# A change to a kernel

A Trainium2 kernel in raw Bass. Each change is traced through the code before it is run; then its result is given, and at the end why.

## The inputs

The reference program's inputs, by name, type and shape:

~~~text
x: float32 [8, 256, 256]
ctx_768: float32 [8, 120, 192]
L0_attn_in_proj_weight: float32 [768, 256]
L0_attn_in_proj_bias: float32 [768]
L0_attn_out_proj_weight: float32 [256, 256]
L0_attn_out_proj_bias: float32 [256]
L0_xattn_Wq: float32 [256, 256]
L0_xattn_bq: float32 [256]
L0_xattn_Wk: float32 [192, 256]
L0_xattn_bk: float32 [256]
L0_xattn_Wv: float32 [192, 256]
L0_xattn_bv: float32 [256]
L0_ffn_gate_w: float32 [256, 8]
L0_ffn_w1: float32 [8, 256, 1024]
L0_ffn_b1: float32 [8, 1024]
L0_ffn_w2: float32 [8, 1024, 256]
L0_ffn_b2: float32 [8, 256]
L1_attn_qw: float32 [256, 256]
L1_attn_kw: float32 [256, 256]
L1_attn_vw: float32 [256, 256]
L1_attn_ow: float32 [256, 256]
L1_xattn_w_q: float32 [256, 256]
L1_xattn_b_q: float32 [256]
L1_xattn_w_k: float32 [192, 256]
L1_xattn_b_k: float32 [256]
L1_xattn_w_v: float32 [192, 256]
L1_xattn_b_v: float32 [256]
L1_xattn_w_o: float32 [256, 256]
L1_xattn_b_o: float32 [256]
L1_ffn_gate_w: float32 [32, 256]
L1_ffn_w_gate_up: float32 [32, 256, 256]
L1_ffn_w_down: float32 [32, 128, 256]
L1_ffn_shared_w_gate_up: float32 [256, 256]
L1_ffn_shared_w_down: float32 [128, 256]
L2_attn_Wq: float32 [256, 256]
L2_attn_bq: float32 [256]
L2_attn_Wkd: float32 [256, 128]
L2_attn_bkd: float32 [128]
L2_attn_Wku: float32 [64, 512]
L2_attn_bku: float32 [512]
L2_attn_Wo: float32 [256, 256]
L2_attn_bo: float32 [256]
L2_xattn_W_d2v: float32 [256, 192]
L2_xattn_b_d2v: float32 [256]
L2_xattn_W_img: float32 [256, 256]
L2_xattn_b_img: float32 [256]
L2_xattn_W_txt: float32 [256, 256]
L2_xattn_b_txt: float32 [256]
L2_xattn_W_att0: float32 [128, 256]
L2_xattn_b_att0: float32 [128]
L2_xattn_W_att1: float32 [128, 256]
L2_xattn_b_att1: float32 [128]
L2_xattn_W_f1: float32 [1024, 512]
L2_xattn_b_f1: float32 [1024]
L2_xattn_W_f2: float32 [256, 1024]
L2_xattn_b_f2: float32 [256]
L2_ffn_Wq: float32 [512, 256]
L2_ffn_keys: float32 [4, 128, 2, 64]
L2_ffn_down_embed: float32 [4096, 256]
L2_ffn_up_embed: float32 [4096, 256]
L2_ffn_Wg: float32 [1024, 256]
L2_ffn_Wu: float32 [1024, 256]
L2_ffn_Wd: float32 [256, 1024]
L3_attn_in_proj_w: float32 [256, 512]
L3_attn_in_proj_b: float32 [512]
L3_attn_conv_w: float32 [256, 1, 3]
L3_attn_conv_b: float32 [256]
L3_attn_logit_a: float32 [256]
L3_attn_ssm_b: float32 [256]
L3_attn_ssm_c: float32 [256]
L3_attn_ssm_d: float32 [256]
L3_attn_out_proj_w: float32 [256, 256]
L3_attn_out_proj_b: float32 [256]
L3_attn_ln_w: float32 [256]
L3_attn_ln_b: float32 [256]
L3_xattn_Wq: float32 [256, 512]
L3_xattn_Wk: float32 [192, 512]
L3_xattn_Wv: float32 [192, 512]
L3_xattn_Wo: float32 [512, 256]
L3_xattn_bo: float32 [256]
L3_ffn_w1: float32 [256, 1024]
L3_ffn_b1: float32 [1024]
L3_ffn_w2: float32 [1024, 256]
L3_ffn_b2: float32 [256]
~~~

## The kernel

This version passes the check below. Parts that the changes do not touch are left out, as marked.

~~~python
import numpy as np
import concourse.bass as bass
from concourse import mybir
from contextlib import ExitStack
F32 = mybir.dt.float32
BF16 = mybir.dt.bfloat16
I32 = mybir.dt.int32
U32 = mybir.dt.uint32
ALU = mybir.AluOpType
ACT = mybir.ActivationFunctionType
AX = mybir.AxisListType
P = 128
B, SEQ, D = 8, 256, 256
T = B * SEQ
CTX, DC = 120, 192
DH = D // P
# ... lines 17 to 21 left out
        self.sem = handle
        self.base = 0
    def at(self, done, step=0, per=1):
        return self.base + step * per + done
class Chain:
    def __init__(self, eng, counts, step=0, per=0):
        self.eng, self.counts, self.step, self.per, self.n = eng, counts, step, per, 0
    def __call__(self, ins):
        self.n += 1
        ins.then_inc(self.counts.sem, 1)
        self.eng.wait_ge(self.counts.sem, self.counts.at(self.n, self.step, self.per))
def columns(*fields):
    at, out = 0, {}
# ... lines 35 to 39 left out
PACK = {
# ... lines 41 to 56 left out
    "L3x": columns(("wq", 2 * 512), ("wk", 2 * 512), ("wv", 2 * 512), ("wo", 4 * 256), ("bo", 2)),
}
CONST, CONST_N = columns(("ident", P), ("mean", P), ("cos", SEQ), ("sin", SEQ), ("eps", 1))
CONSTB, CONSTB_N = columns(("mask_same", P), ("mask_causal", P), ("mask_later", P), ("before", P), ("ones", P),
                           ("one", P))
HEADS16 = {
    "L0a": dict(kv="x", keys="same", mix=True),
    "L1a": dict(kv="x", keys="causal", rope=True),
    "L1x": dict(kv="c", keys="cross"),
    "L2a": dict(kv="lat", keys="causal"),
}
ATTENTION = {
    "L0x": dict(nkc=120, heads=1, hd=256, kv="c"),
# ... lines 70 to 78 stand in the diff
           "raised", "rounded", "floored", "shifts", "decay", "padded", "scanned", "gated", "summed", "bit_max",
           "bit_gmax", "bit_q", "bit_mm", "bit_lin", "fused", "fused_out", "qh_ready", "row_ready", "put",
           "x_even", "x_odd", "y_even", "y_odd", "y_done", "got_even", "got_odd", "got_head0", "got_head1",
           "got_head2", "got_head3", "zeroed", "filled", "ticked", "routed", "centred", "used", "dotted", *(f"tile{t}" for t in range(16)),
# ... lines 83 to 93 stand in the diff
CH = 512
NCH = T // CH
class Norm:
    def __init__(self, nc, c, name, y, ctx, out=None, fed=False):
        def sb(nm, shape):
            return ctx.enter_context(nc.sbuf_tensor(f"{name}_{nm}", shape, F32))
        self.fed = fed
        self.nc, self.c, self.y, self.out = nc, c, y, c.xT if out is None else out
        self.d2 = sb("d2", [P, 2, DH, CH])
        self.r, self.r2, self.t = sb("root", [P, 2, CH]), sb("square", [P, 2, CH]), sb("newton", [P, 2, CH])
    def cols(self, t, n):
        return t[:, :, n * CH:(n + 1) * CH]
# ... lines 106 to 108 left out
        s, nc, ps = self.c.sig, self.nc, self.c.psum
# ... lines 110 to 128 left out
    def act(self, act):
        s, nc, ps = self.c.sig, self.nc, self.c.psum
        nc.scalar.preload_act_table_set("natural_log_exp_and_others")
        for i in range(NCH + 1):
# ... lines 133 to 139 left out
            if n >= 0:
# ... lines 141 to 144 left out
                nc.scalar.activation(root, ps[:, self.banks(n)[1], :], ACT.Ln, bias=self.c.eps).then_inc(s["ln_ready"].sem, 1)
# ... lines 146 to 150 left out
        s, nc, ps = self.c.sig, self.nc, self.c.psum
        V = nc.vector
# ... lines 153 to 191 left out
def attention_stage(nc, c, name):
    a = ATTENTION[name]
    s = c.sig
    heads, hd, nkc, kv = a["heads"], a["hd"], a["nkc"], a["kv"]
    DV = heads * hd
    CT = DV // P
    wide = hd > P
    HB = 1 if wide else max(hd, 32)
    G = CT if wide else heads * HB // P
    PERG = 1 if wide else P // HB
    NH = 1 if wide else 2
    U = heads // NH
    mask = a.get("mask")
    causal = mask == "mask_causal"
    same = mask == "mask_same"
    mix = a.get("mix")
    rope = a.get("rope")
    ctx_keys = kv == "c"
    KTOK = CTX if ctx_keys else SEQ
    VT = 1 if ctx_keys else 2
    KN = CTX if ctx_keys else P
    KR = {"x": (P, P), "c": (P, DC - P), "lat": (64,)}[kv]
    KCH, KCHN = (B * CTX // 2, 2) if ctx_keys else (CH, NCH)
    w = c.w[name]
    bias = "bq" in w
    out_bias = "bo" in w
    out_proj = "wo" in w
    scale = float(hd) ** -0.5
    UP = 2 * U
    first = (0, P) if causal else (0, nkc)
    width = (P, nkc) if causal else (nkc, nkc)
    SC = first[1] + width[1]
    def tiles(qt):
        if same:
            return [(0, qt)]
        if causal:
            return [(kt * P, kt) for kt in range(qt + 1)]
        return [(0, 0)]
    def blocks():
        for i in range(NH):
            slot = 0
            for qt in range(2):
                for col, vt in tiles(qt):
                    yield i, qt, col, vt, slot
                    slot += 1
    NS = max(b[4] for b in blocks()) + 1
    def head_rows(u, i):
        h = u * 2 + i
        return h, h // PERG, slice(HB * (h % PERG), HB * (h % PERG) + HB)
    with ExitStack() as ctx:
        def sb(nm, shape, dt=F32, where=ctx):
            return where.enter_context(nc.sbuf_tensor(f"{name}_{nm}", shape, dt))
        Q = sb("Q", [P, G, T])
        K = sb("K", [P, G, B * KTOK])
        V = sb("V", [P, B * VT, DV])
        ps = c.psum
# ... lines 248 to 250 left out
        with ExitStack() as part:
            lat = sb("lat", [64, 1, T], F32, part) if kv == "lat" else None
            l2 = sb("l2", [64, 2, 2, CH], F32, part) if kv == "lat" else None
            R = sb("R", [P, G, CH], F32, part) if rope else None
# ... lines 255 to 258 left out
            with nc.Block() as block:
# ... lines 260 to 277 left out
                        e.then_inc(s["permuted"].sem, 1)
# ... lines 279 to 283 left out
                                pool.wait_ge(s["rope_mul"].sem, s["rope_mul"].at(r + 1, n, 2))
                                o = buf[:, :, bass.ds(n * CH, CH)]
                                nc.gpsimd.tensor_tensor(o, o, R[:, :, :], ALU.add).then_inc(s["rope_add"].sem, 1)
# ... lines 287 to 290 left out
                        pe.wait_ge(s["permuted"].sem, s["permuted"].at(1))
# ... lines 292 to 294 left out
                                pe.wait_ge(s["rope_mul"].sem, s["rope_mul"].at(r, n, 2))
# ... lines 296 to 298 left out
                                mm.then_inc(s["rope_proj"].sem, 1)
# ... lines 300 to 302 left out
                                pe.wait_ge(s["q_evac"].sem, s["q_evac"].at(g + 1 - G, n, G))
# ... lines 304 to 306 left out
                                pe.wait_ge(s["lat_ready"].sem, s["lat_ready"].at(0, n))
# ... lines 308 to 311 left out
                                mm.then_inc(s["lat_proj"].sem, 1)
                            pe.wait_ge(s["lat_ready"].sem, s["lat_ready"].at(NCH))
                        for n in range(KCHN):
                            for g in range(G):
                                pe.wait_ge(s["k_evac"].sem, s["k_evac"].at(g + 1 - G, n, G))
                                project("wk", ps[:, 4 + g, 0:KCH], ksrc, ktiles, g, n * KCH, KCH).then_inc(s["k_proj"].sem, 1)
                    if rope:
                        pe.wait_ge(s["rope_mul"].sem, s["rope_mul"].at(2 * NCH))
                    else:
                        pe.wait_ge(s["q_evac"].sem, s["q_evac"].at(G * NCH))
# ... lines 322 to 324 left out
                            pe.wait_ge(s["v_evac"].sem, s["v_evac"].at(t - 3))
# ... lines 326 to 328 left out
                        mm.then_inc(s["v_proj"].sem, 1)
                @block.scalar
                def _(act):
                    c.wait_weights(act, name)
                    if not rope:
                        with act.Fori(0, NCH) as n:
                            for g in range(G):
                                act.wait_ge(s["q_proj"].sem, s["q_proj"].at(g + 1, n, G))
                                nc.scalar.activation(Q[:, g, bass.ds(n * CH, CH)], ps[:, g, :], ACT.Identity,
                                                     bias=w["bq"][:, g:g + 1] if bias else 0.0).then_inc(s["q_evac"].sem, 1)
                    if kv == "lat":
                        with act.Fori(0, NCH // 2) as n:
                            for h in range(2):
                                act.wait_ge(s["lat_proj"].sem, s["lat_proj"].at(h + 1, n, 2))
                                for k in range(2):
                                    e = nc.scalar.activation(l2[:, h, k, :], ps[0:64, 4 + k, :], ACT.Gelu,
                                                             bias=w["bkd"][0:64, k:k + 1])
                                e.then_inc(s["lat_gelu"].sem, 1)
                @block.vector
                def _(dve):
                    c.wait_weights(dve, name)
                    if rope:
                        with dve.Fori(0, NCH) as n:
                            for r, buf in enumerate((Q, K)):
                                dve.wait_ge(s["rope_proj"].sem, s["rope_proj"].at(r + 1, n, 2))
                                dve.wait_ge(s["rope_add"].sem, s["rope_add"].at(r, n, 2))
# ... lines 355 to 362 left out
                                e.then_inc(s["rope_mul"].sem, 1)
                    else:
                        if kv == "lat":
                            with dve.Fori(0, NCH // 2) as n:
                                for h in range(2):
                                    dve.wait_ge(s["lat_gelu"].sem, s["lat_gelu"].at(h + 1, n, 2))
                                    nc.vector.tensor_tensor(lat[:, 0, bass.ds((2 * n + h) * CH, CH)], l2[:, h, 0, :], l2[:, h, 1, :],
                                                            ALU.add).then_inc(s["lat_ready"].sem, 1)
                        with dve.Fori(0, KCHN) as n:
                            for g in range(G):
                                dve.wait_ge(s["k_proj"].sem, s["k_proj"].at(g + 1, n, G))
# ... lines 374 to 378 left out
                                e.then_inc(s["k_evac"].sem, 1)
                    for t in range(B * VT):
                        dve.wait_ge(s["v_proj"].sem, s["v_proj"].at(t + 1))
                        if "bv" in w:
                            e = nc.vector.tensor_tensor(V[0:KN, t, :], ps[0:KN, t % 4, 0:DV], w["bv"][0:KN, :], ALU.add)
                        else:
                            e = nc.vector.tensor_copy(V[0:KN, t, :], ps[0:KN, t % 4, 0:DV])
                        e.then_inc(s["v_evac"].sem, 1)
            counts = dict(v_proj=B * VT, v_evac=B * VT, permuted=1 if mix else 0)
            if rope:
                counts.update(rope_proj=2 * NCH, rope_mul=2 * NCH, rope_add=2 * NCH)
            else:
                counts.update(q_proj=G * NCH, q_evac=G * NCH, k_proj=G * KCHN, k_evac=G * KCHN)
            if kv == "lat":
                counts.update(lat_proj=NCH, lat_gelu=NCH, lat_ready=NCH)
# ... lines 394 to 577 stand in the diff
            with nc.Block() as block:
                @block.tensor
                def _(pe):
                    def produce(n):
                        if n >= 2:
                            pe.wait_ge(s["y_ready"].sem, s["y_ready"].at(n - 1))
                        for o in range(DH):
                            for t in range(CT):
                                mm = nc.tensor.matmul(ps[:, 4 + 2 * (n % 2) + o, :], w["wo"][:, t * D + o * P:t * D + o * P + P],
                                                      AT[:, t, n * CH:(n + 1) * CH], start=(t == 0), stop=(t == CT - 1))
                        mm.then_inc(s["out_ready"].sem, 1)
                    norm.pe(pe, produce if out_proj else None)
# ... lines 590 to 593 left out
                def _(dve):
                    link = Chain(dve, s["dve_chain"])
                    def produce(n):
                        cols = slice(n * CH, (n + 1) * CH)
                        if out_proj:
                            dve.wait_ge(s["out_ready"].sem, s["out_ready"].at(n + 1))
# ... lines 600 to 615 left out
def heads_stage(nc, c, name):
    a = HEADS16[name]
    s, w, ps = c.sig, c.w[name], c.psum
    kv, keys, mix, rope = a["kv"], a["keys"], a.get("mix"), a.get("rope")
    ctx_keys = kv == "c"
    KTOK = CTX if ctx_keys else SEQ
    VT = 1 if ctx_keys else 2
    KN = CTX if ctx_keys else P
    KR = {"x": (P, P), "c": (P, DC - P), "lat": (64,)}[kv]
    KCH, KCHN = (B * CTX // 2, 2) if ctx_keys else (CH, NCH)
    bias, out_bias = "bq" in w, "bo" in w
    scale = float(HD) ** -0.5
    NT = T // P
    with ExitStack() as ctx:
        def sb(nm, shape, dt=F32, where=ctx):
            return where.enter_context(nc.sbuf_tensor(f"{name}_{nm}", shape, dt))
        Q = sb("Q", [P, G4, T])
        K = sb("K", [P, G4, B * KTOK])
        V = sb("V", [P, B * VT, HEADS * HP])
        AT = Q
# ... lines 636 to 641 left out
        with ExitStack() as part:
            lat = sb("lat", [64, 1, T], F32, part) if kv == "lat" else None
            l2 = sb("l2", [64, 2, 2, CH], F32, part) if kv == "lat" else None
            R = sb("R", [P, 2, DH, CH], F32, part) if rope else None
            Qc = sb("Qc", [P, DH, T], F32, part)
            Kc = sb("Kc", [P, DH, B * KTOK], F32, part)
# ... lines 648 to 650 left out
            items = [("q", n, CH) for n in range(NCH)], [("k", n, KCH) for n in range(KCHN)]
            if rope:
                items = [x for pair in zip(*items) for x in pair]
            else:
                items = items[0] + items[1]
# ... lines 656 to 658 left out
                    sp.wait_ge(s["rope_add"].sem, s["rope_add"].at(2 * n + (1 if kind == "q" else 2)))
# ... lines 660 to 667 left out
                    sp.wait_ge(s["q_clear"].sem, s["q_clear"].at(n // 2 + 1))
                else:
                    sp.wait_ge(s["k_clear"].sem, s["k_clear"].at(1))
# ... lines 671 to 673 left out
            with nc.Block() as block:
# ... lines 675 to 683 left out
                    sp.wait_ge(s["laid_q"].sem, s["laid_q"].at(64 * NCH))
                    sp.wait_ge(s["laid_k"].sem, s["laid_k"].at(64 * KCHN))
# ... lines 686 to 698 left out
                        e.then_inc(s["permuted"].sem, 1)
                    for n in range(2):
                        nc.gpsimd.memset(Q[:, :, n * T // 2:(n + 1) * T // 2], 0.0).then_inc(s["q_clear"].sem, 1)
                    pads = V[:, :, :].rearrange("p t (h d) -> p t h d", d=HP)
                    nc.gpsimd.memset(pads[:, :, :, HD:HD + 1], 1.0)
                    nc.gpsimd.memset(pads[:, :, :, HD + 1:HP], 0.0).then_inc(s["padded_v"].sem, 1)
# ... lines 705 to 707 left out
                                pool.wait_ge(s["rope_mul"].sem, s["rope_mul"].at(r + 1, n, 2))
                                nc.gpsimd.tensor_tensor(buf[:, :, n * CH:(n + 1) * CH], buf[:, :, n * CH:(n + 1) * CH], R[:, r, :, :], ALU.add)\
                                    .then_inc(s["rope_add"].sem, 1)
# ... lines 711 to 714 left out
                        pe.wait_ge(s["permuted"].sem, s["permuted"].at(1))
# ... lines 716 to 719 left out
                                    pe.wait_ge(s["rope_mul"].sem, s["rope_mul"].at(2 * n + r - 1))
# ... lines 721 to 723 left out
                                mm.then_inc(s["rope_proj"].sem, 1)
# ... lines 725 to 729 left out
                                    pe.wait_ge(s["q_evac"].sem, s["q_evac"].at(i - 3))
# ... lines 731 to 733 left out
                                pe.wait_ge(s["lat_ready"].sem, s["lat_ready"].at(0, n))
# ... lines 735 to 738 left out
                                mm.then_inc(s["lat_proj"].sem, 1)
                            pe.wait_ge(s["lat_ready"].sem, s["lat_ready"].at(NCH))
# ... lines 741 to 744 left out
                                    pe.wait_ge(s["k_evac"].sem, s["k_evac"].at(i - 3))
                                project("wk", ps[:, 4 + i % 4, 0:KCH], ksrc, ktiles, g, n * KCH, KCH).then_inc(s["k_proj"].sem, 1)
                    if rope:
                        pe.wait_ge(s["rope_mul"].sem, s["rope_mul"].at(2 * NCH - 1))
                    else:
                        pe.wait_ge(s["q_evac"].sem, s["q_evac"].at(DH * NCH))
# ... lines 751 to 753 left out
                            pe.wait_ge(s["v_evac"].sem, s["v_evac"].at(t - 3))
# ... lines 755 to 757 left out
                        mm.then_inc(s["v_proj"].sem, 1)
                @block.scalar
                def _(act):
                    c.wait_weights(act, name)
                    if not rope:
                        for n in range(NCH):
                            for g in range(DH):
                                i = DH * n + g
                                act.wait_ge(s["q_proj"].sem, s["q_proj"].at(i + 1))
                                nc.scalar.activation(Qc[:, g, n * CH:(n + 1) * CH], ps[:, i % 4, :], ACT.Identity,
                                                     bias=w["bq"][:, g:g + 1] if bias else 0.0).then_inc(s["q_evac"].sem, 1)
                    def latent():
                        for n in range(NCH):
                            act.wait_ge(s["lat_proj"].sem, s["lat_proj"].at(n + 1))
                            for k in range(2):
                                e = nc.scalar.activation(l2[:, n % 2, k, :], ps[0:64, 4 + k, :], ACT.Gelu,
                                                         bias=w["bkd"][0:64, k:k + 1])
                            e.then_inc(s["lat_gelu"].sem, 1)
# ... lines 776 to 780 left out
                    nc.vector.memset(K[:, :, :], -1.0).then_inc(s["k_clear"].sem, 1)
# ... lines 782 to 786 left out
                                dve.wait_ge(s["rope_proj"].sem, s["rope_proj"].at(r + 1, n, 2))
                                if n:
                                    dve.wait_ge(s["rope_add"].sem, s["rope_add"].at(2 * n + r - 1))
                                nc.vector.tensor_tensor(halves(buf[:, :, n * CH:(n + 1) * CH]), halves(ps[:, 4 * r:4 * r + DH, :]), cos, ALU.mult)
                                nc.vector.tensor_tensor(halves(R[:, r, :, :]), halves(ps[:, 4 * r + DH:4 * r + 2 * DH, :]), sin, ALU.mult)\
                                    .then_inc(s["rope_mul"].sem, 1)
# ... lines 793 to 795 left out
                                dve.wait_ge(s["lat_gelu"].sem, s["lat_gelu"].at(n + 1))
                                nc.vector.tensor_tensor(lat[:, 0, n * CH:(n + 1) * CH], l2[:, n % 2, 0, :], l2[:, n % 2, 1, :],
                                                        ALU.add).then_inc(s["lat_ready"].sem, 1)
# ... lines 799 to 801 left out
                                dve.wait_ge(s["k_proj"].sem, s["k_proj"].at(i + 1))
                                nc.vector.tensor_scalar(Kc[:, g, n * KCH:(n + 1) * KCH], ps[:, 4 + i % 4, 0:KCH], w["bk"][:, g:g + 1], None,
                                                        ALU.add).then_inc(s["k_evac"].sem, 1)
                    dve.wait_ge(s["padded_v"].sem, s["padded_v"].at(1))
                    for t in range(B * VT):
                        dve.wait_ge(s["v_proj"].sem, s["v_proj"].at(t + 1))
# ... lines 808 to 813 left out
                        e.then_inc(s["v_evac"].sem, 1)
# ... lines 815 to 834 left out
        NU = len(units)
# ... lines 836 to 861 left out
            MC = sb("MC", [P, 2, 4, HEADS * HP], F32, part)
# ... lines 863 to 890 left out
                            mm.then_inc(s["sc_done"].sem, 1)
                        else:
                            pe.wait_ge(s["mx_done"].sem, s["mx_done"].at((k + 1) * per_chunk))
# ... lines 894 to 897 left out
                            mm.then_inc(s["mt_done"].sem, 1)
                @block.vector
                def _(dve):
                    nc.vector.memset(MC[:, :, :, :], 0.0).then_inc(s["dve_chain"].sem, 1)
# ... lines 902 to 950 left out
                    def scores(u):
                        x, g = units[u]
                        if u:
                            pe.wait_ge(s["ex_done"].sem, s["ex_done"].at(u))
                        if mask_t:
                            mask_banks(0, mask_t)
                        for k0, kn, q0, qn, col in key_pairs(x):
                            for h in range(4):
                                mm = nc.tensor.matmul(ps[0:kn, h, col:col + qn], K[rows_of[h], g, k0:k0 + kn],
                                                      Q[rows_of[h], g, q0:q0 + qn], start=not mask_t, stop=True,
                                                      skip_group_check=True)
                        mm.then_inc(s["st_done"].sem, 1)
                    def values(u):
                        x, g = units[u]
                        pe.wait_ge(s["ex_done"].sem, s["ex_done"].at(u + 1))
                        if u >= 2:
                            pe.wait_ge(s["av_free"].sem, s["av_free"].at(u - 1))
                        for n, (k0, kn, q0, qn, col) in enumerate(key_pairs(x)):
                            vt = k0 // KN
                            o0 = n * P if keys == "causal" else col
                            for h in range(4):
                                hh = 4 * g + h
                                mm = nc.tensor.matmul(ps[rows_of[h], 4 + u % 2, o0:o0 + qn], V[0:kn, vt, hh * HP:(hh + 1) * HP],
                                                      PT[0:kn, u % 2, h, col:col + qn],
                                                      start=(n == 0 or keys != "causal"), stop=(n == 1 or keys != "causal"),
                                                      skip_group_check=True)
                        mm.then_inc(s["av_done"].sem, 1)
# ... lines 978 to 1054 left out
def moe_top1_stage(nc, c, ins):
    name = "L0f"
    s, w, ps = c.sig, c.w[name], c.psum
    E, F = 8, 1024
    FT = F // P
# ... lines 1060 to 1062 left out
    TILES = T // TILE + E - 1
# ... lines 1064 to 1066 left out
        def sb(nm, shape, dt=F32, where=ctx):
            return where.enter_context(nc.sbuf_tensor(f"{name}_{nm}", shape, dt))
# ... lines 1069 to 1208 left out
            def loop(eng, tile):
                with eng.Fori(0, TILES // 2) as n:
                    for k in range(2):
                        tile(n, k, False)
                tile(TILES // 2, 0, True)
# ... lines 1214 to 1245 left out
                    def turn(n, k):
                        pe.wait_ge(s[x_in[k % 2]].sem, s[x_in[k % 2]].at(16 * (k // 2 + 1), n, 16))
                        for q in range(TQ):
                            for j in range(DH):
                                mm = nc.tensor.transpose(ps[:, 4, j * TILE + q * P:j * TILE + q * P + P],
                                                         xe[:, k % 2, q, j * P:(j + 1) * P], c.ident)
                        mm.then_inc(s["turned"].sem, 1)
# ... lines 1253 to 1347 left out
def fixed_ffn_stage(nc, c, ins):
# ... lines 1349 to 1351 left out
    FT = F // P
    with ExitStack() as ctx:
        def sb(nm, shape, dt=F32):
            return ctx.enter_context(nc.sbuf_tensor(f"{name}_{nm}", shape, dt))
# ... lines 1356 to 1360 left out
        VL = 5
# ... lines 1362 to 1452 left out
def ssm_stage(nc, c, ins):
    name = "L3a"
    s, w, ps = c.sig, c.w[name], c.psum
    with ExitStack() as ctx:
        Y = ctx.enter_context(nc.sbuf_tensor(f"{name}_Y", [P, DH, T], F32))
        work = ctx.enter_context(ExitStack())
        def sb(nm, shape, dt=F32):
            return work.enter_context(nc.sbuf_tensor(f"{name}_{nm}", shape, dt))
# ... lines 1461 to 1467 left out
        VL = SCAN + 1
        def loop(eng, body):
            with eng.Fori(0, B // 2 - 1) as n:
                for h in range(2):
                    body(2 * n + h, h, True)
            for h in range(2):
                body(B - 2 + h, h, h == 0)
# ... lines 1475 to 1486 left out
                def body(b, h, more):
                    if more:
                        pe.wait_ge(s["q_evac"].sem, s["q_evac"].at(2, b, 2))
                        pe.wait_ge(s["k_evac"].sem, s["k_evac"].at(2, b, 2))
                        project_in(b + 1)
                    pe.wait_ge(s["normed"].sem, s["normed"].at(2, b, 2))
                    for o in range(DH):
                        for j in range(DH):
                            mm = nc.tensor.matmul(ps[:, 4 + h, o * SEQ:(o + 1) * SEQ], w["out"][:, j * D + o * P:j * D + o * P + P],
                                                  G[:, h, j, :], start=(j == 0), stop=(j == DH - 1))
                    mm.then_inc(s["out_ready"].sem, 1)
# ... lines 1498 to 1511 left out
                def body(b, h, more):
                    if more:
                        act.wait_ge(s["normed"].sem, s["normed"].at(0, b, 2))
                        evacuate(b + 1, 1 - h)
                    for k in range(2):
                        act.wait_ge(s["scanned"].sem, s["scanned"].at(k + 1, b, 2))
                        nc.scalar.activation(Z[:, h, k, :], Z[:, h, k, :], ACT.Silu).then_inc(s["gated"].sem, 1)
# ... lines 1519 to 1540 left out
                def body(b, h, more):
                    link = Chain(dve, s["dve_chain"], b, VL)
                    if more:
                        scan(b + 1, 1 - h, link)
                    for k in range(2):
                        dve.wait_ge(s["gated"].sem, s["gated"].at(k + 1, b, 2))
                        dve.wait_ge(s["k_evac"].sem, s["k_evac"].at(k + 1, b, 2))
                        nc.vector.tensor_tensor(G[:, h, k, :], U[:, h, k, :], Z[:, h, k, :], ALU.mult).then_inc(s["normed"].sem, 1)
                    dve.wait_ge(s["out_ready"].sem, s["out_ready"].at(1, b))
                    for k in range(2):
                        e = nc.vector.scalar_tensor_tensor(Y[:, k, bass.ds(b * SEQ, SEQ)], ps[:, 4 + h, k * SEQ:(k + 1) * SEQ],
                                                           w["bout"][:, k:k + 1], c.xT[:, k, bass.ds(b * SEQ, SEQ)], ALU.add, ALU.add)
                    link(e)
                    assert link.n == 1 + (SCAN if more else 0), link.n
# ... lines 1555 to 1592 left out
def bitnet_stage(nc, c, ins):
# ... lines 1594 to 1599 left out
    FT = F // P
    order = list(BITNET)
    with ExitStack() as ctx:
        def sb(nm, shape, dt=F32, where=ctx):
            return where.enter_context(nc.sbuf_tensor(f"{name}_{nm}", shape, dt))
# ... lines 1605 to 1753 left out
        with ExitStack() as part:
# ... lines 1755 to 1761 left out
            def turn(k, n, a, h):
                return s[k].at(2 * a + h + 1, n, 4)
            with nc.Block() as block:
# ... lines 1765 to 1811 left out
                def _(dve):
                    VL = 8
# ... lines 1814 to 1939 left out
        def sb(nm, shape, dt=F32, where=ctx):
            return where.enter_context(nc.sbuf_tensor(f"{name}_{nm}", shape, dt))
# ... lines 1942 to 2128 left out
                    def turn(e):
                        pe.wait_ge(s[x_in[e % NB]].sem, s[x_in[e % NB]].at(32 * (e // NB + 1)))
                        if e >= 2:
                            pe.wait_ge(s["evac_a"].sem, s["evac_a"].at(e - 1))
                        for q in range(2):
                            for j in range(DH):
                                mm = nc.tensor.transpose(ps[:, e % 2, j * CAP + q * P:j * CAP + q * P + P],
                                                         xe[:, e % NB, q, j * P:(j + 1) * P], c.ident)
                        mm.then_inc(s["turned"].sem, 1)
# ... lines 2138 to 2264 left out
        def sb(nm, shape, dt=F32):
            return work.enter_context(nc.sbuf_tensor(f"{name}_{nm}", shape, dt))
# ... lines 2267 to 2411 left out
                def exps(t):
                    act.wait_ge(s["pk_cent"].sem, s["pk_cent"].at(t + 1))
                    nc.scalar.activation(sc[:, :, :], sc[:, :, :], ACT.Exp).then_inc(s["pk_prob"].sem, 1)
# ... lines 2415 to 2763 left out
~~~

## The check

Each version is built for the chip and then run in the instruction-level simulator with its race detector on. The run must end, and the outputs must be finite and agree with the reference within bounds. A version can fail by a data race, a semaphore race, a deadlock, NaN or inf, wrong values, a read of memory that it has not written, or a refusal by the build. The simulator fills memory that was never written with NaN and refuses most reads of bytes that still belong to an earlier tile.

## Change 1, to the kernel above

~~~diff
--- before.py
+++ after.py
@@ -70,9 +70,9 @@
     "L3x": dict(nkc=120, heads=8, hd=64, kv="c"),
 }
 STAGES = ["L0a", "L0x", "L0f", "L1a", "L1x", "L1f", "L2a", "L2x", "L2f", "L3a", "L3x", "L3f"]
-SIGNALS = ["xs_ready", "q_proj", "q_evac", "k_proj", "k_evac", "lat_proj", "lat_ready", "lat_gelu", "masked",
-           "maxed", "inverted", "permuted", "rope_proj", "rope_mul", "rope_add", "v_proj", "v_evac", "scores",
-           "negmax", "probs", "turned", "evac_a", "evac_b", "mixed", "normed", "at_ready", "at_evac", "out_ready",
+SIGNALS = ["xs_ready", "q_proj", "q_evac", "k_proj", "k_evac", "lat_proj", "lat_ready", "lat_gelu",
+           "permuted", "rope_proj", "rope_mul", "rope_add", "v_proj", "v_evac", "scores",
+           "negmax", "probs", "turned", "evac_a", "evac_b", "mixed", "normed", "at_ready", "out_ready",
            "y_ready", "mean_ready", "d_ready", "sq_ready", "var_ready", "x_ready", "veps_ready", "ln_ready",
            "root_ready", "exp_ready", "newton", "dve_chain", "loaded", "pack_even_landed", "pack_odd_landed", "route_pe", "route_dve",
            "route_act", "even_landed", "hidden_pe", "hidden", "down_pe", "acc_done", "down_free", "ends", "rise",
@@ -83,11 +83,11 @@
            *(f"expert{k}" for k in range(4)),
            "pk_q", "pk_qe", "pk_sim", "pk_sime", "pk_cent", "pk_prob", "pk_routed", "pk_up", "pk_silu", "pk_hid", "pk_part",
            "pk_down", "pk_dots", "pk_gate", "pk_mix", "pk_diag", "pk_used", "pk_ycopy", "pk_yturn", "pk_yadd", "pk_dadd",
-           "padded_v", "q_clear", "k_clear", "laid_q", "laid_k", "put0", "put1", *(f"laid_a{n}" for n in range(4)), "sc_done", "mx_done", "mt_done", "mt_added", "st_done", "ex_done", "av_done", "av_free",
+           "padded_v", "q_clear", "k_clear", "laid_q", "laid_k", "put0", "put1", *(f"laid_a{n}" for n in range(4)), "sc_done", "mx_done", "mt_done", "mt_added", "mt_copied", "st_done", "ex_done", "av_done", "av_free",
            "at_done"]
 FREE_AT_START = dict(x_ready=1, acc_done=1, down_free=1, fused_out=2, y_even=1, y_odd=1, ticked=1, routed=1,
                      used=4, normed=1, q_evac=4, k_evac=4, lat_ready=1, rope_mul=1, rope_add=1, scores=9, turned=2, mixed=2,
-                     at_evac=1, evac_a=1, evac_b=1, hidden=8, down_pe=2, y_done=2)
+                     evac_a=1, evac_b=1, hidden=8, down_pe=2, y_done=2)
 FILLS = 17
 class Core:
     pass
@@ -394,184 +394,153 @@
             for k, n in counts.items():
                 s[k].base += n
         AT = sb("AT", [P, CT, T])
+        if wide:
+            units = [[(0, 2 * u, [(slice(0, P), 0), (slice(0, P), 1)]), (2, 2 * u + 1, [(slice(0, P), 0), (slice(0, P), 1)])]
+                     for u in range(B // 2)]
+        else:
+            units = [[(2 * i + j, b, [(slice(hd * i, hd * (i + 1)), 2 * half + j)]) for j in range(2) for i in range(2)]
+                     for b in range(B) for half in range(2)]
+        NU = len(units)
+        PB = 1 if wide else 2
         with ExitStack() as part:
-            Qc = sb("Qc", [P, 2, G, SEQ], F32, part)
-            Kc = sb("Kc", [P, 2, G, KTOK], F32, part)
-            Pr = sb("Pr", [P, 2, NH, SC], F32, part)
-            PT = sb("PT", [P, 2, NH, NS, P], F32, part)
-            mx = sb("mx", [P, 2, NH, 2], F32, part)
-            nm = sb("nm", [P, 2, NH, 2], F32, part)
-            rs = sb("rs", [P, 2, 2, heads], F32, part)
-            rr = sb("rr", [P, 2, 2, heads], F32, part)
-            A = sb("A", [P, 2, DV], F32, part)
-            def pair_units():
-                return [(h, u, h * U + u) for h in range(2) for u in range(U)]
-            def later(n, v, by):
-                v += by
-                m, v = n + v // UP, v % UP
-                if isinstance(n, int) and m >= B // 2:
-                    return None
-                return m, v // U, v % U, v
-            def loop(eng, body):
-                with eng.Fori(0, B // 2 - 1) as n:
-                    body(n)
-                body(B // 2 - 1)
+            MC = sb("MC", [P, 2, 2, P], F32, part)
+            MT = sb("MT", [P, 2, SEQ], F32, part)
+            PT = sb("PT", [P, 2, 2, PB * SEQ], F32, part)
+            DN = sb("DN", [P, 2 * SEQ], F32, part)
+            ones = sb("ones", [P, P], F32, part)
+            def key_cols(b):
+                return slice(b * CTX, (b + 1) * CTX)
+            def half_rows(r):
+                return slice(64 * (r // 2), 64 * (r // 2) + 64)
             with nc.Block() as block:
                 @block.gpsimd
                 def _(pool):
-                    with pool.Fori(0, B // 2) as n:
-                        for h in range(2):
-                            b = 2 * n + h
-                            pool.wait_ge(s["scores"].sem, s["scores"].at((h - 1) * U, n, UP))
-                            nc.gpsimd.tensor_copy(Qc[:, h, :, :], Q[:, :, bass.ds(b * SEQ, SEQ)])
-                            last = nc.gpsimd.tensor_copy(Kc[:, h, :, :], K[:, :, bass.ds(b * KTOK, KTOK)])
-                            last.then_inc(s["xs_ready"].sem, 1)
+                    nc.gpsimd.memset(ones[:, :], 1.0).then_inc(s["mt_copied"].sem, 1)
                 @block.tensor
                 def _(pe):
-                    def scores(m, h, u, v):
-                        if u == 0:
-                            pe.wait_ge(s["xs_ready"].sem, s["xs_ready"].at(h + 1, m, 2))
-                        for i in range(NH):
-                            bank = 2 * (v % 2) + i
-                            for qt in range(2):
-                                k0, k1 = (qt * P, qt * P + P) if same else (0, (qt + 1) * P) if causal else (0, CTX)
-                                for g in range(G) if wide else (head_rows(u, i)[1],):
-                                    rows = slice(0, P) if wide else head_rows(u, i)[2]
-                                    mm = nc.tensor.matmul(ps[:, bank, first[qt]:first[qt] + k1 - k0],
-                                                          Qc[rows, h, g, qt * P:qt * P + P], Kc[rows, h, g, k0:k1],
-                                                          start=not wide or g == 0,
-                                                          stop=not wide or g == G - 1, skip_group_check=True)
-                        mm.then_inc(s["scores"].sem, 1)
-                    def turn(n, h, u, v):
-                        pe.wait_ge(s["probs"].sem, s["probs"].at(v + 1, n, UP))
-                        pe.wait_ge(s["evac_a"].sem, s["evac_a"].at(v, n, UP))
-                        if NH > 1:
-                            pe.wait_ge(s["evac_b"].sem, s["evac_b"].at(v, n, UP))
-                        for i, qt, col, vt, slot in blocks():
-                            mm = nc.tensor.transpose(ps[0:KN, 4 + i, slot * P:slot * P + P],
-                                                     Pr[:, v % 2, i, first[qt] + col:first[qt] + col + KN], c.ident[:, :])
-                        mm.then_inc(s["turned"].sem, 1)
-                    def mix_values(n, h, u, v):
-                        if u == 0:
-                            pe.wait_ge(s["at_evac"].sem, s["at_evac"].at(h, n, 2))
-                        pe.wait_ge(s["evac_a"].sem, s["evac_a"].at(v + 1, n, UP))
-                        if NH > 1:
-                            pe.wait_ge(s["evac_b"].sem, s["evac_b"].at(v + 1, n, UP))
-                        for i, qt, col, vt, slot in blocks():
-                            hh = 0 if wide else 2 * u + i
-                            tl = tiles(qt)
-                            mm = nc.tensor.matmul(ps[:, 6 + qt, hh * hd:(hh + 1) * hd], PT[0:KN, v % 2, i, slot, :],
-                                                  V[0:KN, bass.ds((2 * n + h) * VT + vt, 1), hh * hd:(hh + 1) * hd]
-                                                  .rearrange("p a d -> p (a d)"),
-                                                  start=(vt == tl[0][1]), stop=(vt == tl[-1][1]))
-                        mm.then_inc(s["mixed"].sem, 1)
-                    def outputs(n, h):
-                        pe.wait_ge(s["normed"].sem, s["normed"].at(2 * h + 2, n, 4))
+                    def scores(u):
+                        if u:
+                            pe.wait_ge(s["mx_done"].sem, s["mx_done"].at(u))
                         for qt in range(2):
-                            for t in range(CT):
-                                mm = nc.tensor.transpose(ps[:, 6 + t // 2, (t % 2) * SEQ + qt * P:(t % 2) * SEQ + qt * P + P],
-                                                         A[:, qt, t * P:(t + 1) * P], c.ident[:, :])
-                        mm.then_inc(s["at_ready"].sem, 1)
-                    def body(n):
-                        for h, u, v in pair_units():
-                            turn(n, h, u, v)
-                            nxt = later(n, v, 2)
-                            if nxt:
-                                scores(*nxt)
-                            mix_values(n, h, u, v)
-                            if u == U - 1:
-                                outputs(n, h)
-                    scores(0, 0, 0, 0)
-                    scores(0, 1 // U, 1 % U, 1)
-                    loop(pe, body)
+                            for r, b, parts in units[u]:
+                                q0 = b * SEQ + qt * P
+                                col = (r % 2 * 2 + qt) * CTX
+                                for k, (rows, g) in enumerate(parts):
+                                    mm = nc.tensor.matmul(ps[:, r // 2, col:col + CTX], Q[rows, g, q0:q0 + P], K[rows, g, key_cols(b)],
+                                                          start=(k == 0), stop=(k == len(parts) - 1), skip_group_check=True)
+                        mm.then_inc(s["sc_done"].sem, 1)
+                    def maxima(u):
+                        pe.wait_ge(s["mx_done"].sem, s["mx_done"].at(u + 1))
+                        if u:
+                            pe.wait_ge(s["mt_copied"].sem, s["mt_copied"].at(u + 1))
+                        for qt in range(2):
+                            mm = nc.tensor.transpose(ps[:, 7, qt * P:(qt + 1) * P], MC[:, u % 2, qt, :], c.ident)
+                        mm.then_inc(s["mt_done"].sem, 1)
+                    def turned_scores(u):
+                        if u:
+                            pe.wait_ge(s["ex_done"].sem, s["ex_done"].at(u))
+                        pe.wait_ge(s["mt_copied"].sem, s["mt_copied"].at(u + 2))
+                        for j in range(PB):
+                            heads_j = [x for x in units[u] if x[0] % 2 == j]
+                            for k in range(len(heads_j[0][2])):
+                                for r, b, parts in heads_j:
+                                    rows, g = parts[k]
+                                    nc.tensor.matmul(ps[0:CTX, 2 + r // 2, j * SEQ:(j + 1) * SEQ], K[rows, g, key_cols(b)],
+                                                     Q[rows, g, b * SEQ:(b + 1) * SEQ], start=(k == 0), stop=False, skip_group_check=True)
+                            for r, b, parts in heads_j:
+                                mm = nc.tensor.matmul(ps[0:CTX, 2 + r // 2, j * SEQ:(j + 1) * SEQ],
+                                                      c.ident[half_rows(r), 64 * (r // 2) + j:64 * (r // 2) + j + 1].broadcast_to([64, CTX]),
+                                                      MT[half_rows(r), u % 2, :], start=False, stop=True, skip_group_check=True)
+                        mm.then_inc(s["st_done"].sem, 1)
+                    def values(u):
+                        pe.wait_ge(s["ex_done"].sem, s["ex_done"].at(u + 1))
+                        if u:
+                            pe.wait_ge(s["at_done"].sem, s["at_done"].at(u))
+                        for r, b, parts in units[u]:
+                            i, j = r // 2, r % 2
+                            probs = PT[0:CTX, u % 2, i, j * SEQ:(j + 1) * SEQ]
+                            if wide:
+                                for o in range(DH):
+                                    nc.tensor.matmul(ps[:, 4 + o, i * SEQ:(i + 1) * SEQ], V[0:CTX, b, o * P:(o + 1) * P], probs,
+                                                     start=True, stop=True, skip_group_check=True)
+                            else:
+                                h = 2 * parts[0][1] + i
+                                nc.tensor.matmul(ps[hd * i:hd * (i + 1), 4, j * SEQ:(j + 1) * SEQ], V[0:CTX, b, h * hd:(h + 1) * hd],
+                                                 probs, start=True, stop=True, skip_group_check=True)
+                        for r, b, parts in units[u]:
+                            i, j = r // 2, r % 2
+                            probs = PT[0:CTX, u % 2, i, j * SEQ:(j + 1) * SEQ]
+                            if wide:
+                                mm = nc.tensor.matmul(ps[:, 6, i * SEQ:(i + 1) * SEQ], ones[0:CTX, :], probs,
+                                                      start=True, stop=True, skip_group_check=True)
+                            else:
+                                mm = nc.tensor.matmul(ps[hd * i:hd * (i + 1), 6, j * SEQ:(j + 1) * SEQ], ones[0:CTX, 0:hd],
+                                                      probs, start=True, stop=True, skip_group_check=True)
+                        mm.then_inc(s["av_done"].sem, 1)
+                    pe.wait_ge(s["mt_copied"].sem, s["mt_copied"].at(1))
+                    scores(0)
+                    maxima(0)
+                    scores(1)
+                    for u in range(NU):
+                        turned_scores(u)
+                        if u + 1 < NU:
+                            maxima(u + 1)
+                        if u + 2 < NU:
+                            scores(u + 2)
+                        if u:
+                            values(u - 1)
+                    values(NU - 1)
                 @block.scalar
                 def _(act):
-                    def exps(m, h, u, v):
-                        act.wait_ge(s["negmax"].sem, s["negmax"].at(v + 1, m, UP))
-                        act.wait_ge(s["turned"].sem, s["turned"].at(v - 1, m, UP))
-                        for i in range(NH):
-                            for qt in range(2):
-                                at = slice(first[qt], first[qt] + width[qt])
-                                hh = 0 if wide else 2 * u + i
-                                e = nc.scalar.activation(Pr[:, v % 2, i, at], ps[:, 2 * (v % 2) + i, at], ACT.Exp,
-                                                         bias=nm[:, v % 2, i, qt:qt + 1], scale=scale,
-                                                         accum_out=rs[:, h, qt, hh:hh + 1])
-                        e.then_inc(s["probs"].sem, 1)
-                    def body(n):
-                        for h, u, v in pair_units():
-                            nxt = later(n, v, 1)
-                            if nxt:
-                                exps(*nxt)
-                            if NH > 1:
-                                act.wait_ge(s["turned"].sem, s["turned"].at(v + 1, n, UP))
-                                act.wait_ge(s["mixed"].sem, s["mixed"].at(v - 1, n, UP))
-                                nc.scalar.copy(PT[0:KN, v % 2, 1, :, :], ps[0:KN, 5, 0:NS * P]
-                                               .rearrange("p (n q) -> p n q", q=P)).then_inc(s["evac_b"].sem, 1)
-                            if u == U - 1:
-                                b = 2 * n + h
-                                act.wait_ge(s["at_ready"].sem, s["at_ready"].at(h + 1, n, 2))
-                                at = ps[:, 6:6 + CT // 2, :].rearrange("p n (t q) -> p (n t) q", q=SEQ)
-                                if mix:
-                                    for t in range(CT):
-                                        for qt in range(2):
-                                            e = nc.scalar.copy(
-                                                AT[:, t, :].rearrange("p (s q) -> p s q", s=B)[:, :, bass.ds(b * 32 + qt * 16, 16)],
-                                                at[:, t, qt * P:(qt + 1) * P].rearrange("p (s q) -> p s q", s=B))
-                                else:
-                                    e = nc.scalar.copy(AT[:, :, bass.ds(b * SEQ, SEQ)], at)
-                                e.then_inc(s["at_evac"].sem, 1)
-                    exps(0, 0, 0, 0)
-                    loop(act, body)
+                    def copy_maxima(u):
+                        act.wait_ge(s["mt_done"].sem, s["mt_done"].at(u + 1))
+                        if u >= 2:
+                            act.wait_ge(s["st_done"].sem, s["st_done"].at(u - 1))
+                        nc.scalar.activation(MT[:, u % 2, :], ps[:, 7, 0:SEQ], ACT.Copy, scale=-1.0).then_inc(s["mt_copied"].sem, 1)
+                    act.wait_ge(s["mt_copied"].sem, s["mt_copied"].at(1))
+                    copy_maxima(0)
+                    for u in range(NU):
+                        act.wait_ge(s["st_done"].sem, s["st_done"].at(u + 1))
+                        if u >= 2:
+                            act.wait_ge(s["av_done"].sem, s["av_done"].at(u - 1))
+                        nc.scalar.activation(PT[0:CTX, u % 2, :, :], ps[0:CTX, 2:4, 0:PB * SEQ], ACT.Exp, scale=scale)\
+                            .then_inc(s["ex_done"].sem, 1)
+                        if u + 1 < NU:
+                            copy_maxima(u + 1)
                 @block.vector
                 def _(dve):
-                    def negmax(m, h, u, v):
-                        dve.wait_ge(s["scores"].sem, s["scores"].at(v + 1, m, UP))
-                        k = 2 * (v % 2)
-                        if mask:
-                            own = ps[:, k:k + NH, 0:2 * nkc].rearrange("p h (q n) -> p h q n", n=nkc)[:, :, :, 0:P]
-                            nc.vector.tensor_tensor(own, own, c.masks[mask].unsqueeze(1).unsqueeze(1).broadcast_to([P, NH, 2, P]),
-                                                    ALU.add).then_inc(s["masked"].sem, 1)
-                            dve.wait_ge(s["masked"].sem, s["masked"].at(v + 1, m, UP))
-                        if causal:
-                            for qt in range(2):
-                                e = nc.vector.tensor_reduce(mx[:, v % 2, :, qt], ps[:, k:k + NH, first[qt]:first[qt] + width[qt]],
-                                                            AX.X, ALU.max)
+                    link = Chain(dve, s["dve_chain"])
+                    link(nc.vector.memset(MC[:, :, :, :], 0.0))
+                    def largest(u):
+                        dve.wait_ge(s["sc_done"].sem, s["sc_done"].at(u + 1))
+                        if u >= 2:
+                            dve.wait_ge(s["mt_done"].sem, s["mt_done"].at(u - 1))
+                        own = MC[:, u % 2, :, :].rearrange("p q (i j) -> p i j q", i=2)[:, :, 0:PB, :]
+                        nc.vector.tensor_reduce(own, ps[:, 0:2, 0:PB * 2 * CTX].rearrange("p i (j q n) -> p i j q n", j=PB, n=CTX),
+                                                AX.X, ALU.max).then_inc(s["mx_done"].sem, 1)
+                    def divide(u):
+                        dve.wait_ge(s["av_done"].sem, s["av_done"].at(u + 1))
+                        link(nc.vector.reciprocal(DN[:, :], ps[:, 6, :]))
+                        r, b, parts = units[u][0]
+                        if wide:
+                            out = AT[:, :, b * SEQ:(b + 2) * SEQ]
+                            total = DN[:, :].unsqueeze(1).broadcast_to([P, DH, 2 * SEQ])
+                            nc.vector.tensor_tensor(out, ps[:, 4:6, :], total, ALU.mult).then_inc(s["at_done"].sem, 1)
                         else:
-                            e = nc.vector.tensor_reduce(mx[:, v % 2, :, :], ps[:, k:k + NH, 0:SC]
-                                                        .rearrange("p h (q n) -> p h q n", n=nkc), AX.X, ALU.max)
-                        e.then_inc(s["maxed"].sem, 1)
-                        dve.wait_ge(s["maxed"].sem, s["maxed"].at(v + 1, m, UP))
-                        nc.vector.tensor_scalar(nm[:, v % 2, :, :], mx[:, v % 2, :, :], -scale, None, ALU.mult)\
-                            .then_inc(s["negmax"].sem, 1)
-                    def body(n):
-                        for h, u, v in pair_units():
-                            dve.wait_ge(s["turned"].sem, s["turned"].at(v + 1, n, UP))
-                            dve.wait_ge(s["mixed"].sem, s["mixed"].at(v - 1, n, UP))
-                            nc.vector.tensor_copy(PT[0:KN, v % 2, 0, :, :], ps[0:KN, 4, 0:NS * P]
-                                                  .rearrange("p (n q) -> p n q", q=P)).then_inc(s["evac_a"].sem, 1)
-                            nxt = later(n, v, 2)
-                            if nxt:
-                                negmax(*nxt)
-                            if u == U - 1:
-                                dve.wait_ge(s["mixed"].sem, s["mixed"].at(v + 1, n, UP))
-                                nc.vector.reciprocal(rr[:, h, :, :], rs[:, h, :, :]).then_inc(s["inverted"].sem, 1)
-                                dve.wait_ge(s["inverted"].sem, s["inverted"].at(h + 1, n, 2))
-                                for qt in range(2):
-                                    nc.vector.tensor_tensor(A[:, qt, :].rearrange("p (h d) -> p h d", d=hd),
-                                                            ps[:, 6 + qt, 0:DV].rearrange("p (h d) -> p h d", d=hd),
-                                                            rr[:, h, qt, :].unsqueeze(2).broadcast_to([P, heads, hd]),
-                                                            ALU.mult).then_inc(s["normed"].sem, 1)
-                    negmax(0, 0, 0, 0)
-                    negmax(0, 1 // U, 1 % U, 1)
-                    loop(dve, body)
-            counts = dict(xs_ready=B, scores=B * U, maxed=B * U, negmax=B * U, probs=B * U, turned=B * U, evac_a=B * U,
-                          mixed=B * U, normed=2 * B, at_ready=B, at_evac=B, inverted=B)
-            if NH > 1:
-                counts["evac_b"] = B * U
-            if mask:
-                counts["masked"] = B * U
-            for k, n in counts.items():
-                s[k].base += n
+                            g = parts[0][1]
+                            out = AT[:, g:g + 2, b * SEQ:(b + 1) * SEQ]
+                            nc.vector.tensor_tensor(out, ps[:, 4, :].rearrange("p (g q) -> p g q", g=2),
+                                                    DN[:, :].rearrange("p (g q) -> p g q", g=2), ALU.mult).then_inc(s["at_done"].sem, 1)
+                    for u in range(NU + 1):
+                        if u < NU:
+                            largest(u)
+                        if u >= 2:
+                            divide(u - 2)
+                    divide(NU - 1)
+                    s["dve_chain"].base += link.n
+            for k in ("sc_done", "mx_done", "mt_done", "st_done", "ex_done", "av_done", "at_done"):
+                s[k].base += NU
+            s["mt_copied"].base += NU + 1
         with ExitStack() as part:
             y = Q[:, 0:DH, :]
             norm = Norm(nc, c, name + "_norm", y, part, fed=True) if G >= DH else None
~~~

### Trace

1. Hunks in order.
 - SIGNALS: `masked`, `maxed`, `inverted`, `at_evac` go; `mt_copied` comes. FREE_AT_START loses `at_evac`.
 - `attention_stage`, setup: `units`, `NU`, `PB`; buffers Qc, Kc, Pr, mx, nm, rs, rr, A go; MC, MT, DN, `ones` come and PT takes a new shape.
 - Pool: one memset of `ones`.
 - PE: `scores` (banks 0,1), `maxima` (bank 7), `turned_scores` (banks 2,3), `values` (banks 4 to 6).
 - ACT: `copy_maxima` and Exp. DVE: `largest` and `divide`. Bases advance by NU, with `mt_copied` by NU + 1.

2. Which stages run this? ATTENTION holds L0x (heads 1, hd 256) and L3x (heads 8, hd 64), both with `kv="c"` and nkc 120. No mask, mix or rope remains. L0x: CT=2, G=2, NU=4, PB=1. L3x: CT=4, G=4, NU=16, PB=2. With 8 heads, g = 2*half + j covers 0..3, so the hard-wired `range(2)` fits. Whether unprinted code names a removed signal cannot be told. Every printed use of the four lay in the removed block.

3. Scores layout. L3x: r = 2i + j gives bank i and column (2j + qt)*120; the last is 360..480, inside 512. L0x: r = 0 or 2 gives banks 0 and 1, columns 0..240. Do row tiles share a bank? In L3x rows 0:64 always write bank 0 and rows 64:128 bank 1. The Trainium skill's PSUM page says writes from different row tiles into one bank collide, and here they are kept apart. In L0x k=0 starts and k=1 accumulates onto the same columns, with no other start in that bank between them.

4. `largest`. The input `ps[:, 0:2, 0:PB*240]` is fully written. It is viewed p,i,j,q,n with n reduced; four free dims are within the 4-D layout. The output `own` is [P,2,PB,2] at MC column 64i + j. Its other columns are zero from the memset, and `link` waits on that memset before `largest(0)`. Slot reuse: `largest(2)` waits `mt_done.at(1)`, maxima(0) complete. `largest(15)` waits at(14), maxima(13), which is the same slot.

5. `maxima` transposes MC to bank 7, with row 64i + j holding the maximum of head (i,j) and columns qt*128. For u=1 it waits `mt_copied.at(2)`: the memset plus copy 0. For u=15 it waits at(16), copies 0..14. Bank 7 is therefore free each time.

6. Could `mt_copied` be met by the wrong increment? Pool adds one and ACT adds the others. ACT first executes `act.wait_ge(... at(1))`, so the first count can only be Pool's. PE's at(1) therefore proves `ones` is written, and `turned_scores(u)` waiting at(u+2) proves copy u. Final total is NU + 1, matching the base.

7. `copy_maxima`: ACT Copy with scale -1 reads all 128 written rows of bank 7. The MT slot for u=2 waits `st_done.at(1)`, turned_scores(0) done; for u=15 it waits at(14), turned_scores(13). All 128 rows of MT are finite.

8. `turned_scores` accumulation. L0x starts bank 2 then bank 3, adds k=1 to both, then adds the maximum term with start=False. Interleaving is across banks, so `first_mm` harms nothing. L3x: j=0 completes columns 0:256 in both banks, then j=1 starts at 256:512. Clearing finished groups' bits does not clear data. The stationary column `ident[64i:64i+64, 64i+j]` has its one at local row j, so the product adds MT row 64i + j = -max to all 120 keys. Row tile i writes bank 2 + i in L3x. In L0x the full-array matmul and the half-row matmul into one bank overlap in array rows, so they are not two disjoint row tiles. The broadcast is a zero element step inside dim 1, with partitions still stepping by dim 0.

9. Exp reads `ps[0:120, 2:4, 0:PB*256]` and writes PT of the same shape. scale*(s - max) is the previous formula, so exponents stay near or below zero. PE's next write to banks 2,3 waits `ex_done.at(u)`. Exp(2) waits `av_done.at(1)`, values(0) complete, before reusing PT slot 0.

10. `values`. L0x: output half o to bank 4+o, columns i*256, batch 2u+i; `AT[:, :, b*SEQ:(b+2)*SEQ]` receives the same order. L3x: h = 2g+i, V columns 64h, output partitions 64i, columns j*256. `AT[:, g:g+2, ...]` with first g = 2*half matches head h at tile h//2, row 64*(h%2). Contraction is 120 rows for both column tiles, and their quadrants differ, so their start flags do not meet. `ones` gives the sum on each matching partition, filling all of bank 6. PT and V rows 120..127 are never read.

11. `divide`: `link` waits on the reciprocal before DN is read, as a same-engine read after write needs. Can the next reciprocal overwrite DN early? divide(1) waits `av_done.at(2)`; values(1) waited `at_done.at(1)`, the multiply of divide(0). That closes it, and the same wait frees banks 4..6. Each multiply has one PSUM input, DN being SBUF. `dve_chain` gains link.n = NU + 1 increments and the same base.

12. Cycle hunt, L0x. PE: scores0, maxima0, scores1, turned0, maxima1, scores2, turned1, maxima2, scores3, values0, turned2, maxima3, values1, turned3, values2, values3. DVE: largest0, 1, 2, divide0, largest3, divide1, divide2, divide3. scores2 needs largest1, which needs scores1 only. maxima3 needs largest3, behind divide0, behind values0, already issued. values1 needs divide0; values3 needs divide2, which needs values2. ACT copy(u+1) follows exp(u) and needs maxima(u+1), issued right after turned(u). For L3x at u=8, maxima(9) needs largest(9) behind divide(6), needing values(6), issued at u=7. No cycle.

13. Bank sharing across engines: DVE reads 0,1 while PE's next scores waits `mx_done`. ACT has 2,3 and 7, DVE has 4..6, each guarded above. Removing the Pool copies is safe because PE reads Q and K in a new Block after the evacuations.

14. Space: L3x scratch is MC 2 KiB, MT 2, PT 8, DN 2, ones 0.5, less than the old Qc 8, Kc 3.75, Pr 3.75, PT 4, A 4. L0x shrinks too. Signals fall by three.

15. Forecast: no fault found. The riskiest new access is the broadcast identity matmul reading MT, accumulated into the open group in banks 2,3; `mt_copied.at(u + 2)` and start=False close it. The remaining risk is in builder rules or unprinted uses of the removed signals.

Verdict before the run: it passes the check (chance of passing: 86 in 100).

### Result

The version passed the check. It also gave the right result on a Trainium2 chip.

## Why change 1 passed

A near version failed with a data race:

~~~text
PsumBankConflict: PSUM bank conflict (core 0): PE WRITE(psum) and the earlier PE WRITE(psum) both use PSUM bank 2, partitions 0-31, and nothing orders them: the earlier instruction is PE instruction #7183 and engine PE is only synchronized with PE instructions through #7172. PSUM collision: two Tensor Engine matmuls from different row tiles (stationary operands at SBUF partitions 0 and 32, tiling mode 32x128) write the same PSUM bank quadrant (partitions 0-119 and 0-119) without ordering. The PE array runs different row tiles of one tiling mode concurrently; on trn2 this is NRT error 1004 (PSUM_COLLISION) at 4 or more fp32 columns per matmul and silently wrong sums at 1-2 columns.
[cut]
~~~

From that version to this one (the hunks that bear on the fault; 5 others are left out):

~~~diff
--- before.py
+++ after.py
@@ -407,8 +407,10 @@
             MT = sb("MT", [P, 2, SEQ], F32, part)
             PT = sb("PT", [P, 2, 2, PB * SEQ], F32, part)
-            DN = sb("DN", [P, 2, 2 * SEQ], F32, part)
+            DN = sb("DN", [P, 2 * SEQ], F32, part)
             ones = sb("ones", [P, P], F32, part)
             def key_cols(b):
                 return slice(b * CTX, (b + 1) * CTX)
+            def half_rows(r):
+                return slice(64 * (r // 2), 64 * (r // 2) + 64)
             with nc.Block() as block:
                 @block.gpsimd
@@ -447,6 +449,7 @@
                                                      Q[rows, g, b * SEQ:(b + 1) * SEQ], start=(k == 0), stop=False, skip_group_check=True)
                             for r, b, parts in heads_j:
-                                mm = nc.tensor.matmul(ps[0:CTX, 2 + r // 2, j * SEQ:(j + 1) * SEQ], ones[32 * r:32 * r + 32, 0:CTX],
-                                                      MT[32 * r:32 * r + 32, u % 2, :], start=False, stop=True, skip_group_check=True)
+                                mm = nc.tensor.matmul(ps[0:CTX, 2 + r // 2, j * SEQ:(j + 1) * SEQ],
+                                                      c.ident[half_rows(r), 64 * (r // 2) + j:64 * (r // 2) + j + 1].broadcast_to([64, CTX]),
+                                                      MT[half_rows(r), u % 2, :], start=False, stop=True, skip_group_check=True)
                         mm.then_inc(s["st_done"].sem, 1)
                     def values(u):
@@ -521,13 +516,14 @@
                         if u >= 2:
                             dve.wait_ge(s["mt_done"].sem, s["mt_done"].at(u - 1))
-                        own = MC[:, u % 2, :, :].rearrange("p q (i j d) -> p i j q d", i=2, d=32)[:, :, 0:PB, :, 0]
+                        own = MC[:, u % 2, :, :].rearrange("p q (i j) -> p i j q", i=2)[:, :, 0:PB, :]
                         nc.vector.tensor_reduce(own, ps[:, 0:2, 0:PB * 2 * CTX].rearrange("p i (j q n) -> p i j q n", j=PB, n=CTX),
                                                 AX.X, ALU.max).then_inc(s["mx_done"].sem, 1)
                     def divide(u):
-                        dve.wait_ge(s["dn_copied"].sem, s["dn_copied"].at(u + 1))
+                        dve.wait_ge(s["av_done"].sem, s["av_done"].at(u + 1))
+                        link(nc.vector.reciprocal(DN[:, :], ps[:, 6, :]))
                         r, b, parts = units[u][0]
                         if wide:
                             out = AT[:, :, b * SEQ:(b + 2) * SEQ]
-                            total = DN[:, u % 2, :].unsqueeze(1).broadcast_to([P, DH, 2 * SEQ])
+                            total = DN[:, :].unsqueeze(1).broadcast_to([P, DH, 2 * SEQ])
                             nc.vector.tensor_tensor(out, ps[:, 4:6, :], total, ALU.mult).then_inc(s["at_done"].sem, 1)
                         else:
~~~

The easiest place to break was the matmul that adds minus the maximum into the open group of banks 2 and 3. In L3x, bank `2 + r // 2` takes heads r = 0 and 1 (bank 2) or r = 2 and 3 (bank 3).

The near version took its operands from `ones[32 * r:32 * r + 32, 0:CTX]` and `MT[32 * r:32 * r + 32, u % 2, :]`. Bank 2 was thus written from row tiles 0 and 32. That is what the message reports: stationary operands at partitions 0 and 32, mode 32x128, two PE writes to bank 2. The matmuls are likely r = 0 and r = 1 of `turned_scores` in L3x, since L0x has only r = 0 and 2. The separate column ranges for j = 0 and j = 1 do not help.

The rule stands in the message and on the PSUM page of the Trainium skill: different row tiles of one tiling mode may not write one bank and quadrant unordered.

In this version `half_rows(r)` gives rows 0:64 for both heads of bank 2 and 64:128 for both of bank 3, the same rows that the L3x K and Q matmuls use. Row 64i + j is then picked by the identity column `64 * (r // 2) + j`, and `largest` lays the maxima out to match with `rearrange("p q (i j) -> p i j q", i=2)`. The sum therefore gains only its own head's maximum.

The trace in hindsight. The forecast was right. Step 8 decided it: "Row tile i writes bank 2 + i in L3x", together with the selection of MT row 64i + j. Step 3 had brought in the row-tile rule for `scores`. Step 15 credits `mt_copied.at(u + 2)` and `start=False`, which close the data order and the accumulation; the row-tile hazard is closed by `half_rows`, as step 8 shows. The result settles the doubt left in step 2 and step 15 about unprinted uses of the removed signals and about builder rules. It also bears out what step 8 says of L0x, where a full-array matmul is followed by a half-row one in one bank: the checker accepted it and the chip gave the right result.

To carry over. When a change slices the contraction rows of a matmul into smaller groups, list for each PSUM bank and quadrant the start rows of every stationary operand that writes it, across all heads. Two unordered row tiles of one tiling mode there collide, even on separate columns.
